# A change to a kernel

A Trainium2 kernel in raw Bass. Each change is traced through the code before it is run; then its result is given, and at the end why.

## The inputs

From the reference program:

~~~python
kernel_name = 'mk_conv_attn_hybrid_d4_conv_nchw512_r4_70652c'
~~~

The reference program's inputs, by name, type and shape:

~~~text
x: float32 [16, 128, 28, 28]
L0_conv_first_factor: float32 [32, 128]
L0_conv_core_tensor: float32 [32, 32, 3, 3]
L0_conv_last_factor: float32 [128, 32]
L0_conv_bias: float32 [128]
L1_conv_w_sieve1: float32 [128, 128]
L1_conv_w_sieve2: float32 [128, 128]
L1_conv_w_source: float32 [128, 128]
L1_conv_w_lin: float32 [128, 128]
L2_attn_Wq: float32 [128, 128]
L2_attn_Wk: float32 [128, 128]
L2_attn_Wv: float32 [128, 128]
L2_attn_Wo: float32 [128, 128]
L2_ffn_Ws: float32 [128, 8]
L2_ffn_bs: float32 [8]
L2_ffn_W1: float32 [8, 128, 512]
L2_ffn_b1: float32 [8, 512]
L2_ffn_W2: float32 [8, 512, 128]
L2_ffn_b2: float32 [8, 128]
L3_attn_w_qkv: float32 [128, 384]
L3_attn_b_qkv: float32 [384]
L3_attn_w_out: float32 [128, 128]
L3_attn_b_out: float32 [128]
L3_ffn_gate_weight: float32 [16, 128]
L3_ffn_w1: float32 [16, 512, 128]
L3_ffn_w2: float32 [16, 128, 512]
~~~

## The kernel

This version passes the check below. Parts that the changes do not touch are left out, as marked.

~~~python
import numpy as np
import concourse.bass as bass
from concourse import mybir
from contextlib import ExitStack
fp32 = mybir.dt.float32
bf16 = mybir.dt.bfloat16
i32 = mybir.dt.int32
ALU = mybir.AluOpType
ACT = mybir.ActivationFunctionType
AX = mybir.AxisListType
P = 128
B = 16
HW = 28
S = HW * HW
# ... lines 15 to 20 left out
        self.eng, self.sem, self.first, self.per_turn, self.n = eng, sem, first, per_turn, 0
    def link(self, ins):
        self.n += 1
        ins.then_inc(self.sem, 1)
        self.eng.wait_ge(self.sem, self.first + self.n)
    def done(self):
        assert self.n == self.per_turn, (self.n, self.per_turn)
class Mem:
# ... lines 29 to 31 left out
    def sb(self, name, shape, dt=fp32):
        return self.stack.enter_context(self.nc.sbuf_tensor(f"{self.stage}_{name}", shape, dt))
    def ps(self, name, shape, dt=fp32):
        return self.stack.enter_context(self.nc.psum_tensor(f"{self.stage}_{name}", shape, dt))
    def sem(self, name):
        self.sems.append(self.nc.alloc_semaphore(f"{self.stage}_{name}"))
        return self.sems[-1]
# ... lines 39 to 42 left out
def conv_stage(nc, a, R):
# ... lines 44 to 46 left out
    with ExitStack() as stack:
        m = Mem(nc, stack, "conv")
        ft3 = m.sb("ft3", [P, KW, RQ])
        core = m.sb("core", [RQ, KW, KW * RQ])
# ... lines 51 to 111 left out
        def run(eng, turn):
            turn(0, None, None)
            turn(1, 0, None)
            with eng.Fori(0, PAIRS - 1) as i:
                for j in range(2):
                    turn(2 * i + j + 2, 2 * i + j + 1, 2 * i + j)
            turn(None, B - 1, B - 2)
            turn(None, None, B - 1)
# ... lines 120 to 258 left out
MROWS = 3
# ... lines 260 to 264 left out
SEG = 256
# ... lines 266 to 268 left out
def checkerboard(t, dst_t):
    pairs = [(t[:, 0:SEG], dst_t[:, 0:SEG])]
# ... lines 271 to 277 left out
def attn_inputs(nc, a, R, qd, kd, vd, names, dilated):
    heads, dim = (D_HEADS, D_DIM) if dilated else (A_HEADS, A_DIM)
    chunks = D_CHUNKS if dilated else [(c * P, P) for c in range(S // P)]
    with ExitStack() as stack:
# ... lines 282 to 331 left out
        def run(eng, norm, project):
            norm(0, True)
            with eng.Fori(0, PAIRS - 1) as i:
                for j in two:
                    project(2 * i + j, i, j, lambda: norm(2 * i + j + 1, False))
            project(B - 2, PAIRS - 1, 0, lambda: norm(B - 1, False))
            project(B - 1, PAIRS - 1, 1, lambda: None)
# ... lines 339 to 531 left out
class Turn:
    def __init__(self, e, lo=None, half=None):
        self.e, self.lo, self.half = e, e if lo is None else lo, e // 2 if half is None else half
    @staticmethod
    def looped(i, c):
        return Turn(2 * i + c, c, i + c // 2)
    def plus(self, n):
        return Turn(self.e + n, self.lo + n, self.half + (self.lo + n) // 2 - self.lo // 2)
    @property
    def side(self):
        return self.lo % 2
    def wait(self, eng, sem, f):
        if f(self.lo) > 0:
            eng.wait_ge(sem, f(self.e))
class Pipeline:
    def __init__(self, steps, rotate, images, older=False):
        self.images = images
# ... lines 549 to 556 left out
        self.first = [0, count(self.of[-1])]
        self.first.append(self.first[1] + count(self.of[0]))
        self.first.append(self.first[2] + count(self.of.get(1, self.of["mid"])))
        self.per_turn = count(self.of["mid"])
    def base(self, lo, e):
# ... lines 562 to 565 left out
        return self.first[3] + self.per_turn * (e - 2) if lo < self.images else self.base(2, e - 1) + sum(
            x[0] in self.rotate for x in self.of[self.images - 1])
    def turn(self, t):
        out, n = [], 0
        for x in self.of.get(t.lo, self.of["mid"]):
            if x[0] in self.rotate:
                out.append((x, self.base(t.lo, t.e) + n, (self.base(t.lo, t.lo) + n) % 2, self.base(t.lo, t.lo) + n))
                n += 1
# ... lines 574 to 589 stand in the diff
TOK = 112
NCH = S // TOK
FF = 512
class Experts:
    def __init__(self, experts, picks):
# ... lines 595 to 598 left out
        self.rows = self.n * REGION + self.spare * TILE
GELU = Experts(8, 1)
SILU = Experts(16, 2)
NEWTON = 3
class Links(Chain):
    def link(self, ins):
        self.n += 1
        ins.then_inc(self.sem, 1)
    def ready(self):
        if self.n:
            self.eng.wait_ge(self.sem, self.first + self.n)
class Router:
    def __init__(self, nc, m, a, R, ex, weight, bias, xs, keep, ident=None):
        self.nc, self.a, self.R, self.ex, self.xs = nc, a, R, ex, xs
        self.weight, self.bias = weight, bias
        E, K = ex.n, ex.picks
        self.place, self.region = keep["place"], keep["region"]
        self.posa, self.gates, self.gates_t = keep.get("posa"), keep.get("gates"), keep.get("gates_t")
# ... lines 617 to 620 left out
        self.before = m.sb("r_before", [TOK, P], bf16)
        self.ones = m.sb("r_ones", [TOK, P], bf16)
        self.rev = m.sb("r_rev", [P, E])
        if K == 1:
            self.lbias = m.sb("r_lbias", [P, E])
        else:
# ... lines 627 to 633 stand in the diff
        self.lg = m.sb("r_lg", [TOK, NCH, E])
        self.eq = m.sb("r_eq", [TOK, NCH, E])
        self.sc = m.sb("r_sc", [TOK, NCH, E])
        self.oh = m.sb("r_oh", [TOK, K, NCH, E])
        self.ohb = m.sb("r_ohb", [TOK, NCH, E], bf16)
        self.slot = m.sb("r_slot", [TOK, NCH, E])
# ... lines 640 to 650 left out
        self.den = m.sb("r_den", [TOK, NCH])
        if K == 2:
            self.w1 = m.sb("r_w1", [TOK, NCH])
# ... lines 654 to 666 stand in the diff
        self.s_xt = m.sem("r_rows_ready")
        self.s_oh = m.sem("r_picks_ready")
# ... lines 669 to 688 left out
    def sp_setup(self, sp):
        E = self.ex.n
        loads = [(self.center[:], self.a["center"]), (self.w[:], self.a[self.weight]), (self.xc[:, 0, :], self.a["before"]),
                 (self.rev[:], self.a[f"rev{E}"]), (self.place[0][:], self.a[f"region{E}"])]
        if self.ex.picks == 1:
# ... lines 694 to 712 stand in the diff
    def dve_setup(self, dve):
        dve.wait_ge(self.s_w, self.WEIGHTS)
# ... lines 715 to 720 left out
    def dve_rows(self, dve, im, rot):
        nc, E = self.nc, self.ex.n
        im.wait(dve, self.s_xt, lambda e: e)
        im.wait(dve, self.s_cs, lambda e: self.PLACE_LINKS * e)
# ... lines 725 to 736 left out
    def dve_picks(self, dve, im):
        nc, E, K = self.nc, self.ex.n, self.ex.picks
        ch = Links(dve, self.s_ch, self.PICK_LINKS * im.e, self.PICK_LINKS)
        lg, oh = self.lg, self.oh
# ... lines 741 to 749 left out
        if K == 1:
# ... lines 751 to 754 left out
            ch.link(nc.vector.tensor_tensor(lg[:], self.eq[:], self.each(self.lbias), ALU.add))
        else:
            ch.ready()
            ch.link(nc.vector.tensor_tensor(lg[:], self.raw[:], self.over(self.rstd[:]), ALU.mult))
        yield
        for k in range(K):
            src = lg if k == 0 else self.lg2
            ch.ready()
            ch.link(nc.vector.tensor_reduce(self.top[:, k, :], src[:], AX.X, ALU.max))
            yield
            ch.ready()
            ch.link(nc.vector.tensor_tensor(self.eq[:], src[:], self.over(self.top[:, k, :]), ALU.is_equal))
# ... lines 767 to 771 left out
            ch.link(nc.vector.tensor_reduce(self.best[:], self.sc[:], AX.X, ALU.max))
            yield
            ch.ready()
            ch.link(nc.vector.tensor_tensor(oh[:, k], self.sc[:], self.over(self.best[:]), ALU.is_equal))
            yield
            if k < K - 1:
                ch.ready()
                ch.link(nc.vector.scalar_tensor_tensor(self.lg2[:], oh[:, 0], -3e38, lg[:], ALU.mult, ALU.add))
                yield
        ch.ready()
        if K == 1:
            nc.vector.tensor_copy(self.ohb[:], oh[:, 0]).then_inc(self.s_oh, 1)
            nc.vector.tensor_tensor(self.df[:], lg[:], self.over(self.top[:, 0, :]), ALU.subtract).then_inc(self.s_df, 1)
        else:
            nc.vector.tensor_tensor(self.ohb[:], oh[:, 0], oh[:, 1], ALU.add).then_inc(self.s_oh, 1)
# ... lines 787 to 790 left out
        ch = Links(dve, self.s_cs, self.PLACE_LINKS * im.e, self.PLACE_LINKS)
# ... lines 792 to 819 left out
        nc, E = self.nc, self.ex.n
# ... lines 821 to 832 left out
        nc, E = self.nc, self.ex.n
# ... lines 834 to 854 left out
    def dve_gates(self, dve, im, ch):
# ... lines 856 to 874 left out
        ch.link(nc.vector.tensor_tensor(self.eq[:], self.oh[:, 0], self.over(self.w1[:]), ALU.mult))
        yield
        ch.ready()
        ch.link(nc.vector.tensor_tensor(self.sc[:], self.oh[:, 1], self.over(self.w2[:]), ALU.mult))
# ... lines 879 to 881 left out
    def pe_gate(self, pe, im, rot):
        pe.wait_ge(self.s_gate, im.e + 1)
        for c in range(NCH):
# ... lines 885 to 900 stand in the diff
        self.nc.gpsimd.memset(self.hold[:], 0.0).then_inc(self.s_hold, 1)
    def pool_scatter(self, pool, im, n):
# ... lines 903 to 908 left out
        pool.indirect_dma_start(self.xs, bass.IndirectOffsetOnAxis(ap=self.posi[im.side][:, k, c:c + 1], axis=0),
# ... lines 910 to 913 left out
def route_tail(nc, a, ex, xs, table, keep, stage, early, s_early, positions=None, counts=None):
    E, K, NT = ex.n, ex.picks, ex.tiles
# ... lines 916 to 918 left out
    with ExitStack() as stack:
# ... lines 920 to 942 left out
        pt = m.ps("turned", [P, BANK])
# ... lines 944 to 951 left out
        with nc.Block() as block:
            @block.sync
            def _(sp):
# ... lines 955 to 962 left out
                for e in range(E):
                    row = sp.value_load(fill[0:1, e:e + 1], min_val=0, max_val=E * REGION - TILE)
                    sp.dma_start(xs[bass.ds(row, TILE), :], zrow[:]).then_inc(s_zero, 16)
# ... lines 966 to 1015 left out
def attention(nc, a, R, qd, kd, vd):
    HEADS4 = 4
    FULL = S // P
    LEFT = S - 32
    UI = 4 * (FULL * HEADS4 + 1)
    PH = UI // 4
    BPH = FULL + 1
    BUN = 4 * BPH
    NP = 20
# ... lines 1025 to 1066 left out
    pipe = Pipeline(steps, ("max", "turn", "compact", "den", "add"), B)
    def image_of(t, x):
        late = (x[0] == "weigh" and weigh_after(x[1]) >= UI) or x == ("take", 3) or x[0] in ("compact", "den", "add")
        return t.plus(-1) if late else t
    with ExitStack() as stack:
# ... lines 1072 to 1080 left out
        pick = m.sb("pick", [P, 16], bf16)
# ... lines 1082 to 1102 left out
        rot = [m.ps(f"rot{b}", [P, 2, BANK]) for b in two]
# ... lines 1104 to 1109 left out
        s_free = m.sem("rot_free")
# ... lines 1111 to 1125 left out
        with nc.Block() as block:
            @block.sync
            def _(sp):
                def load(img, g):
# ... lines 1130 to 1133 left out
                def load_v(img):
                    sp.dma_start(v[img.side][:, :, :].rearrange("k c n -> k (c n)"),
                                 vd[0][bass.ds(img.e, 1), :, :].rearrange("b k n -> (b k) n")).then_inc(s_vl[img.side], 16)
# ... lines 1137 to 1142 left out
                def do(t):
                    nxt = t.plus(1)
                    if t.lo < 0:
                        load_v(nxt)
                    for (x, pos, b, lo) in pipe.turn(t):
                        if x == ("load", 0) and t.lo < B - 1:
                            t.wait(sp, s_o, lambda e: 4 * e)
                            load_v(nxt)
                        if x[0] == "turn":
                            g = x[1]
                            img = nxt if g == 0 else t
                            sp.wait_ge(s_free, pos + 1)
                            for r in range(MROWS):
                                sp.dma_start(q[img.side][g][QROWS + r:QROWS + r + 1, :, :],
                                             mt[g][4 * r:4 * r + 4, :]).then_inc(s_mr[g], 16)
                        if x[0] == "load" and t.lo < B - 2:
# ... lines 1159 to 1165 stand in the diff
                nc.gpsimd.memset(zero[:], 0.0).then_inc(s_zero, 1)
                pool.wait_ge(s_zero, 1)
                pool.wait_ge(s_w, WEIGHTS)
                def do(t):
                    for (x, pos, b, lo) in pipe.turn(t):
                        im = image_of(t, x)
                        if x[0] == "max" and x[1] in (GM - 1, NMX - 1):
                            g = x[1] // GM
                            pool.wait_ge(s_free, pos + 1)
                            ch = Chain(pool, s_ch, 8 * (t.e + 1) + 4 * g, 4)
                            ch.link(nc.gpsimd.tensor_tensor(mx[:, g, FULL, :], mxl[:, g:g + 1].broadcast_to([P, HEADS4]), own[:], ALU.mult))
                            ch.link(nc.gpsimd.tensor_tensor(neg_rest[:, 0], zero[:], mx[:, g], ALU.subtract))
                            ch.link(nc.gpsimd.tensor_tensor(mp[g][:, :, 0, :], neg_rest[:, 0], zero[:], ALU.add))
                            ch.link(nc.gpsimd.tensor_tensor(neg_rest[:, 1], neg_rest[:, 0], mp[g][:, :, 0, :], ALU.subtract))
                            ch.done()
                            nc.gpsimd.tensor_tensor(mp[g][:, :, 1, :], neg_rest[:, 1], zero[:], ALU.add).then_inc(s_mp, 1)
                            pool.wait_ge(s_mp, 4 * (t.e + 1) + 2 * g + 1)
                            nc.gpsimd.tensor_tensor(mp[g][:, :, 2, :], neg_rest[:, 1], mp[g][:, :, 1, :], ALU.subtract).then_inc(s_mp, 1)
                        if x == ("take", 3):
                            pool.wait_ge(s_o, 4 * im.e + 4)
                            im.wait(pool, s_oc, lambda e: e)
                            for g in two:
                                nc.gpsimd.tensor_tensor(o_part[:, g, :], o[g][:], side_of[:, g:g + 1].broadcast_to([P, S]), ALU.mult).then_inc(s_op, 1)
                            pool.wait_ge(s_op, 2 * im.e + 2)
                            nc.gpsimd.tensor_tensor(o_both[:], o_part[:, 0, :], o_part[:, 1, :], ALU.add).then_inc(s_oc, 1)
                pipe.run(pool, do)
            @block.tensor
            def _(pe):
                def do(t):
                    nxt = t.plus(1)
                    for (x, pos, b, lo) in pipe.turn(t):
                        im = image_of(t, x)
                        if lo is not None and lo >= 2:
                            pe.wait_ge(s_free, pos - 1)
                        if x[0] == "score":
# ... lines 1201 to 1206 left out
                            t.wait(pe, s_ex, lambda e: UI * e + bank_left_by(t.side, n) + 1)
# ... lines 1208 to 1230 left out
                        if x[0] == "turn":
# ... lines 1232 to 1235 left out
                            rows = rot[b][0:MROWS * 4, 0, 0:FULL * P // 2].bitcast(bf16)
                            for c in range(FULL):
                                nc.tensor.transpose(rows[:, c * P:(c + 1) * P], mp[g][:, c, :, :].rearrange("k p h -> k (p h)"), ident[:])
                            nc.tensor.matmul(rot[b][0:MROWS * 4, 1, 0:16], mp[g][:, FULL, :, :].rearrange("k p h -> k (p h)"), pick[:], start=True, stop=True).then_inc(s_fill, 1)
                        if x[0] == "weigh":
# ... lines 1241 to 1245 left out
                            if c == 0:
                                t.wait(pe, s_o, lambda e: 4 * e + n // BPH)
# ... lines 1248 to 1259 left out
                        if x[0] == "den":
                            pe.wait_ge(s_free, pos_rec + 1)
# ... lines 1262 to 1265 left out
                        if x[0] == "add":
                            pe.wait_ge(s_free, pos_on + 1)
# ... lines 1268 to 1272 left out
            def _(act):
                def do(t):
                    for (x, pos, b, lo) in pipe.turn(t):
                        im = image_of(t, x)
                        if x[0] == "score":
                            n = x[1]
                            last = (n - NP) // PH * BPH + (n - NP) % PH // HEADS4
                            if (n - NP) % PH % HEADS4 == 0:
                                t.wait(act, s_av, lambda e: BUN * e + last + 1)
                            act.wait_ge(s_sc, UI * t.e + n + 1)
                            nc.scalar.activation(e_[:, n % NP, :], sbank[(n + t.side) % 3][:, 0:HS], ACT.Exp, scale=A_DIM ** -0.5).then_inc(s_ex, 1)
                        if x[0] == "take":
                            ph = x[1]
                            act.wait_ge(s_av, BUN * im.e + BPH * (ph + 1))
                            if ph == 0:
                                im.wait(act, s_oc, lambda e: e)
                            nc.scalar.activation(o[ph // 2][:, ph % 2 * HS:(ph % 2 + 1) * HS], acc[:, 0:HS], ACT.Copy).then_inc(s_o, 1)
# ... lines 1290 to 1298 left out
            def _(dve):
# ... lines 1300 to 1303 left out
                def do(t):
                    nxt, prv = t.plus(1), t.plus(-1)
                    for (x, pos, b, lo) in pipe.turn(t):
                        if x == ("turn", 0):
                            nxt.wait(dve, s_mr[0], lambda e: 16 * MROWS * e)
                        if x == ("turn", 1):
                            t.wait(dve, s_mr[1], lambda e: 16 * MROWS * e)
                        if lo is not None:
                            dve.wait_ge(s_fill, pos + 1)
                        if x[0] == "max":
                            g, i = divmod(x[1], GM)
                            into = mx[:, g, i // HEADS4, i % HEADS4:i % HEADS4 + 1] if i < GM - 1 else mxl[:, g:g + 1]
                            nc.vector.tensor_reduce(into, rot[b][:, :, 0:HS], AX.XY, ALU.max).then_inc(s_free, 1)
                        if x[0] == "turn":
                            nc.vector.tensor_copy(mt[x[1]][:, 0:FULL * P], rot[b][0:MROWS * 4, 0, 0:FULL * P // 2].bitcast(bf16))
                            nc.vector.tensor_copy(mt[x[1]][:, FULL * P:S], rot[b][0:MROWS * 4, 1, 0:16]).then_inc(s_free, 1)
                        if x[0] == "compact":
                            nc.vector.reciprocal(rec[:], rot[b][:, 0, 0:BLK]).then_inc(s_free, 1)
                        if x[0] == "den":
                            dve.wait_ge(s_oc, prv.e + 1)
                            nc.vector.tensor_tensor(halves(on[:]), rot[b][:, :, 0:HS], halves(o_both[:]), ALU.mult).then_inc(s_free, 1)
                        if x[0] == "add":
                            r = halves(R[:, prv.e, :])
                            nc.vector.tensor_tensor(r, rot[b][:, :, 0:HS], r, ALU.add).then_inc(s_free, 1)
                pipe.run(dve, do)
OWN = 2 * SEG + 16
def dilated_inputs(nc, a, R, qd, kd, vd):
    with ExitStack() as stack:
# ... lines 1332 to 1373 left out
        def run(eng, norm, project):
            norm(0, True)
            with eng.Fori(0, PAIRS - 1) as i:
                for j in two:
                    project(2 * i + j, i, j, lambda: norm(2 * i + j + 1, False))
            project(B - 2, PAIRS - 1, 0, lambda: norm(B - 1, False))
            project(B - 1, PAIRS - 1, 1, lambda: None)
        with nc.Block() as block:
            @block.sync
            def _(sp):
# ... lines 1384 to 1390 left out
                with sp.Fori(0, PAIRS) as i:
                    for j in two:
# ... lines 1393 to 1400 left out
                        sp.dma_start(vd[1][bass.ds(img, 1), :, :].rearrange("b k n -> (b k) n"), v16[j][:]).then_inc(s_stored[j], 16)
# ... lines 1402 to 1540 left out
def dilated_attention(nc, a, R, qd, kd, vd, xs, keep):
    NP = 16
# ... lines 1543 to 1552 left out
    def steps(finish, exps, maxima, older):
        out = []
        def score(n):
            if exps:
                out.append(("score", n))
            for gr in range(GROUPS):
                if (exps and 8 * gr + 10 == n) or (finish and 8 * gr + 10 - D_UN == n):
                    out.append(("weigh", gr))
                if (exps and 8 * gr + 13 == n) or (finish and 8 * gr + 13 - D_UN == n):
                    out.append(("take", gr))
        for h in range(D_HEADS):
            score(2 * h)
            if maxima:
                out.append(("max", h))
            score(2 * h + 1)
            if maxima and h == 9:
# ... lines 1569 to 1593 stand in the diff
    with ExitStack() as stack:
        m = Mem(nc, stack, "dil")
        two = range(2)
# ... lines 1597 to 1606 left out
        mask_max = m.sb("mask_max", [16, 256])
        mask_exp = m.sb("mask_exp", [16, 256])
        q = [[m.sb(f"q{s}{g}", [D_KR, 8, OWN], bf16) for g in two] for s in two]
        k_ = [[m.sb(f"k{s}{g}", [D_KR, 8, OWN], bf16) for g in two] for s in two]
        v = [m.sb(f"v{s}", [P, 4, D_HEADS * (D_DIM + 1)]) for s in two]
        v16 = [m.sb(f"v16_{s}", [P, V16]) for s in two]
        e_ = m.sb("exps", [P, NP, BANK])
        e16 = m.sb("exps16", [P, 256])
        sm = m.sb("masked_scores", [16, 256])
        mx = m.sb("mx", [P, D_HEADS, 4])
        mx16 = m.sb("mx16", [16, D_HEADS])
        neg_rest = m.sb("neg_rest", [P, 2, 4, 8])
        neg16 = m.sb("neg16", [16, 2, D_HEADS])
        zero = m.sb("zero", [P, 4, 8])
        mp = [m.sb(f"mp{b}", [P, 4, MROWS, 8], bf16) for b in two]
# ... lines 1622 to 1633 left out
        rot = [m.ps(f"rot{b}", [P, 2, BANK]) for b in two]
# ... lines 1635 to 1643 left out
        s_free = m.sem("rot_free")
        s_sc = m.sem("scores_ready")
        s_ex = m.sem("exps_ready")
        s_e16 = m.sem("exps16_ready")
        s_mx16 = m.sem("mx16_ready")
# ... lines 1649 to 1657 left out
        router = Router(nc, m, a, R, SILU, "L3_router", None, xs, keep, ident32)
        WEIGHTS = 16 * 9
        with nc.Block() as block:
            @block.sync
            def _(sp):
                def load(img, g):
# ... lines 1664 to 1667 left out
                def load_v(img):
                    sp.dma_start(v[img.side][:, :, :].rearrange("k c n -> k (c n)"),
                                 vd[0][bass.ds(img.e, 1), :, :].rearrange("b k n -> (b k) n")).then_inc(s_vl[img.side], 16)
                    sp.dma_start(v16[img.side][0:16, :], vd[1][bass.ds(img.e, 1), :, :].rearrange("b k n -> (b k) n")).then_inc(s_vl[img.side], 16)
                sp.wait_ge(s_zp, 1)
                sp.wait_ge(s_z, 1)
                load(Turn(0), 0)
                load(Turn(0), 1)
                for dst, name in ((wo, "L3_wo"), (b_out, "L3_bo"), (den_c, "L3_den_c"), (den_b, "L3_den_b"), (side_of, "L3_side"), (ones16, "L3_ones16"),
                                  (ident32, "ident"), (mask_max, "mask_max"), (mask_exp, "mask_exp")):
                    sp.dma_start(dst[:], a[name]).then_inc(s_w, 16)
                load(Turn(1), 0)
                load(Turn(1), 1)
                router.sp_setup(sp)
                def do(t):
                    nxt = t.plus(1)
                    if t.lo < 0:
                        load_v(nxt)
                    for (x, pos, b, lo) in pipe.turn(t):
                        if x == ("load", 0) and t.lo < B - 1:
# ... lines 1688 to 1699 stand in the diff
                            g = x[1]
                            img = nxt if g == 0 else t
                            sp.wait_ge(s_free, pos + 1)
                            for r in range(MROWS):
                                sp.dma_start(q[img.side][g][QROWS + r:QROWS + r + 1, :, :], mt[g][8 * r:8 * r + 8, :]).then_inc(s_mr[g], 16)
                        if x[0] == "load" and t.lo < B - 2:
                            g = x[1]
# ... lines 1707 to 1713 stand in the diff
                for g in two:
                    nc.gpsimd.memset(k_[1][g][0:QROWS, :, :].bitcast(fp32), 0.0)
# ... lines 1716 to 1718 left out
                router.pool_setup(pool)
                pool.wait_ge(s_zp, 1)
                pool.wait_ge(s_w, WEIGHTS)
                def do(t):
                    n = 6 * (t.e + 1)
                    for (x, pos, b, lo) in pipe.turn(t):
                        im = image_of(t, x)
# ... lines 1726 to 1734 left out
                        if x[0] == "max" and x[1] in (7, 15):
                            g = x[1] // 8
                            pool.wait_ge(s_free, pos + 1)
# ... lines 1738 to 1742 left out
                        if x[0] == "scatter":
                            router.pool_scatter(pool, im, x[1])
                        if x[0] == "max16":
                            pool.wait_ge(s_mx16, t.e + 2)
                            split(0, mx16[:, :].rearrange("k (g h) -> k g h", g=2), lambda r: neg16[:, r, :].rearrange("k (g h) -> k g h", g=2), lambda p: mp16[0:16, :, p, :], zero[0:16, 0:2, :])
                        if x[0] == "take":
                            gr = x[1]
                            pool.wait_ge(s_o, 4 * im.e + gr + 1)
                            if gr == 0:
                                im.wait(pool, s_oc, lambda e: 3 * e)
                            if gr >= 2:
                                pool.wait_ge(s_oc, 3 * im.e + gr - 1)
                            nc.gpsimd.tensor_tensor(o_part[:, gr % 2, :], o[gr][:], side_of[:, gr:gr + 1].broadcast_to([P, BANK]), ALU.mult).then_inc(s_op, 1)
                            if gr >= 1:
# ... lines 1757 to 1763 stand in the diff
                def do(t):
                    nxt = t.plus(1)
                    for (x, pos, b, lo) in pipe.turn(t):
                        im = image_of(t, x)
                        if lo is not None and lo >= 2:
                            pe.wait_ge(s_free, pos - 1)
                        if x[0] == "score":
# ... lines 1771 to 1777 left out
                            t.wait(pe, s_ex, lambda e: D_UN * e + bank_left_by(k) + 1)
# ... lines 1779 to 1799 left out
                        if x[0] == "turn":
# ... lines 1801 to 1804 left out
                            rows = rot[b][0:MROWS * 8, 0, 0:SEG].bitcast(bf16)
# ... lines 1806 to 1808 left out
                        if x[0] == "weigh":
# ... lines 1810 to 1813 left out
                            im.wait(pe, s_o, lambda e: 4 * e + gr)
# ... lines 1815 to 1828 left out
                        if x[0] == "den":
                            pe.wait_ge(s_free, pos_rec + 1)
# ... lines 1831 to 1834 left out
                        if x[0] == "score16":
# ... lines 1836 to 1840 left out
                        if x[0] == "weigh16":
                            pe.wait_ge(s_e16, t.e + 1)
                            for part in two:
                                for gr in range(GROUPS):
                                    for j in range(4):
                                        h = 4 * gr + j
                                        lhs = v16[t.side][:, 32 * h:32 * h + 32] if part == 0 else ones16[:, gr, :]
                                        ins = nc.tensor.matmul(rot[b][32 * j:32 * j + 32, 0, 16 * part:16 * part + 16], lhs,
# ... lines 1849 to 1867 stand in the diff
                    pos16 = None
                    for (x, pos, b, lo) in pipe.turn(t):
                        im = image_of(t, x)
                        if x[0] == "score":
                            k = x[1]
                            if k % 8 == 0:
                                t.wait(act, s_av, lambda e: 4 * e + k // 8 - 1)
                            act.wait_ge(s_sc, D_UN * t.e + k + 1)
                            nc.scalar.activation(e_[:, k % NP, :], sbank[k % 3][:], ACT.Exp, scale=D_DIM ** -0.5).then_inc(s_ex, 1)
                        if x[0] == "soft":
                            router.act_soft(act, im)
                        if x[0] == "score16":
                            pos16 = pos
                        if x[0] == "exp16":
                            act.wait_ge(s_free, pos16 + 1)
                            t.wait(act, s_on16, lambda e: e)
                            nc.scalar.activation(e16[0:16, :], sm[:], ACT.Exp, scale=D_DIM ** -0.5).then_inc(s_e16, 1)
                        if x[0] == "take":
                            gr = x[1]
                            act.wait_ge(s_av, 4 * im.e + gr + 1)
                            if gr == 0:
                                im.wait(act, s_oc, lambda e: 3 * e)
                            nc.scalar.activation(o[gr][:], acc[:], ACT.Copy).then_inc(s_o, 1)
                act.wait_ge(s_z, 1)
                for s in two:
                    for g in two:
# ... lines 1894 to 1900 stand in the diff
                    nc.vector.memset(k_[0][g][0:QROWS, :, :].bitcast(fp32), 0.0)
                    nc.vector.memset(q[0][g][0:QROWS, :, :].bitcast(fp32), 0.0)
# ... lines 1903 to 1909 left out
                router.dve_setup(dve)
                def do(t):
                    nxt, prv = t.plus(1), t.plus(-1)
                    for (x, pos, b, lo) in pipe.turn(t):
                        if x[0] == "rows":
                            router.dve_router(dve, prv, rot[b])
                        if lo is not None:
                            if x[0] == "turn":
                                (nxt if x[1] == 0 else t).wait(dve, s_mr[x[1]], lambda e: 16 * MROWS * e)
                            dve.wait_ge(s_fill, pos + 1)
                        if x[0] == "max":
                            nc.vector.tensor_reduce(mx[:, x[1], :], rot[b][:, :, :].rearrange("k s (q n) -> k (s q) n", n=SEG), AX.X, ALU.max).then_inc(s_free, 1)
                        if x[0] == "max16":
                            t.wait(dve, s_e16, lambda e: e)
                            nc.vector.tensor_tensor(sm[:], rot[b][0:16, 0, 0:256], mask_max[:], ALU.add).then_inc(s_free, 1)
                            dve.wait_ge(s_free, pos + 1)
                            nc.vector.tensor_reduce(mx16[:], sm[:, :].rearrange("k (h n) -> k h n", n=16), AX.X, ALU.max).then_inc(s_mx16, 1)
                        if x[0] == "turn":
                            nc.vector.tensor_copy(mt[x[1]][:, 0:2 * SEG], rot[b][0:MROWS * 8, 0, 0:SEG].bitcast(bf16))
                            nc.vector.tensor_copy(mt[x[1]][:, 2 * SEG:OWN], rot[b][0:MROWS * 8, 1, 0:8].bitcast(bf16)).then_inc(s_free, 1)
                        if x[0] == "compact":
                            nc.vector.reciprocal(rec[:], rot[b][:, 0, 0:P]).then_inc(s_free, 1)
                        if x[0] == "den":
                            dve.wait_ge(s_oc, 3 * prv.e + 3)
                            nc.vector.tensor_tensor(on[:], rot[b][:, 0, :], o_sum[0][:], ALU.mult).then_inc(s_free, 1)
                        if x[0] == "score16":
                            nc.vector.tensor_tensor(sm[:], rot[b][0:16, 0, 0:256], mask_exp[:], ALU.add).then_inc(s_free, 1)
                        if x[0] == "weigh16":
# ... lines 1938 to 1941 left out
                            nc.vector.tensor_tensor(on16[:], rot[b][:, 0, 0:16], rec16[:], ALU.mult).then_inc(s_free, 1)
                            dve.wait_ge(s_free, pos + 1)
# ... lines 1944 to 1950 stand in the diff
                        if x[0] == "rows":
                            router.dve_rows(dve, prv, rot[b]).then_inc(s_free, 1)
                            pos_rows, picks = pos, router.dve_picks(dve, prv)
                        if x[0] == "pick":
                            if x[1] == router.ROOT:
                                dve.wait_ge(s_free, pos_rows + 1)
                            next(picks)
                        if x[0] == "ranks":
                            router.dve_ranks(dve, image_of(t, x), rot[b]).then_inc(s_free, 1)
                            pos_ranks, places = pos, router.dve_places(dve, image_of(t, x))
                        if x[0] == "place":
                            if x[1] == 0:
                                dve.wait_ge(s_free, pos_ranks + 1)
# ... lines 1964 to 1970 stand in the diff
        m = Mem(nc, stack, stage)
        two = range(2)
# ... lines 1973 to 1975 left out
        router = m.sb("router", [P, E])
        ident = m.sb("ident", [P, P])
        before32 = m.sb("before32", [TOK, P])
        before = m.sb("before", [TOK, P], bf16)
# ... lines 1980 to 1994 left out
        lg = [m.sb(f"lg{j}", [TOK, NCH, E]) for j in two]
# ... lines 1996 to 1999 left out
        oh = [m.sb(f"oh{j}", [TOK, K, NCH, E]) for j in two]
        ohb = [m.sb(f"ohb{j}", [TOK, NCH, E], bf16) for j in two]
        lg2 = m.sb("lg2", [TOK, NCH, E])
        df = [m.sb(f"df{j}", [TOK, NCH, E if K == 1 else 1]) for j in two]
        dfe = [m.sb(f"dfe{j}", [TOK, NCH, E if K == 1 else 1]) for j in two]
        den = m.sb("den", [TOK, NCH])
# ... lines 2006 to 2010 left out
        slot = m.sb("slot", [TOK, NCH, E])
        pick = m.sb("pick", [TOK, NCH, E])
# ... lines 2013 to 2036 left out
        pt = m.ps("turned", [P, 2, BANK])
# ... lines 2038 to 2069 left out
        def run(eng, norm, assign):
            norm(0, True)
            with eng.Fori(0, PAIRS - 1) as i:
                for j in two:
                    assign(2 * i + j, j, lambda: norm(2 * i + j + 1, False))
            assign(B - 2, 0, lambda: norm(B - 1, False))
            assign(B - 1, 1, lambda: None)
        with nc.Block() as block:
            @block.sync
            def _(sp):
# ... lines 2080 to 2098 left out
                for e in range(E):
                    row = sp.value_load(fill[0:1, e:e + 1], min_val=0, max_val=E * REGION - TILE)
                    sp.dma_start(xs[bass.ds(row, TILE), :], zrow[:]).then_inc(s_zero, 16)
# ... lines 2102 to 2206 left out
            def _(dve):
# ... lines 2208 to 2229 left out
                def assign(img, j, last):
# ... lines 2231 to 2248 left out
                    if K == 1:
                        nc.vector.tensor_copy(ohb[j][:], oh[j][:, 0]).then_inc(s_oh, 1)
                        nc.vector.tensor_tensor(df[j][:], lg[j][:], over(top[j][:, 0, :]), ALU.subtract).then_inc(s_df, 1)
                    else:
                        ch.link(nc.vector.scalar_tensor_tensor(lg2[:], oh[j][:, 0], -3e38, lg[j][:], ALU.mult, ALU.add))
                        first_max(lg2[:], top[j][:, 1, :], oh[j][:, 1])
                        nc.vector.tensor_tensor(ohb[j][:], oh[j][:, 0], oh[j][:, 1], ALU.add).then_inc(s_oh, 1)
# ... lines 2256 to 2333 left out
        self.lo = c if i is None else c + UNROLL
# ... lines 2335 to 2347 left out
def first_tiles(sp, ex, table, xs, x, s_x):
    for t in range(AHEAD):
        row = sp.value_load(table[0:1, 0, t:t + 1], min_val=0, max_val=ex.rows - TILE)
        sp.dma_start(x[t][:], xs[bass.ds(row, TILE), :]).then_inc(s_x[t], 16)
def move_tiles(sp, ex, t, table, xs, x, s_x, s_px):
# ... lines 2353 to 2358 left out
    sp.dma_start(x[q][:], xs[bass.ds(row, TILE), :]).then_inc(s_x[q], 16)
def experts_gelu(nc, a, xs, ys, table, w1, w2, s_early):
    ex = GELU
    E, NT = ex.n, ex.tiles
    NX = 4
    with ExitStack() as stack:
# ... lines 2365 to 2381 left out
        py = [m.ps(f"py{n}", [P, BANK]) for n in two]
# ... lines 2383 to 2397 left out
        with nc.Block() as block:
            @block.sync
            def _(sp):
# ... lines 2401 to 2407 left out
                def tile(t):
                    move_tiles(sp, ex, t, table, xs, x, s_x, s_px)
                    if t.lo >= 2:
                        sp.wait_ge(s_y, t.t - 1)
                        sp.dma_start(ys[bass.ds(t.t * TILE - 2 * TILE, TILE), :], y[t.lo % 2][:]).then_inc(s_st[t.lo % 2], 16)
# ... lines 2413 to 2517 left out
        s_t = m.sem("turned")
# ... lines 2519 to 2565 left out
    ex = SILU
    E, NT = ex.n, ex.tiles
# ... lines 2568 to 2574 left out
        only = m.sb("only", [P, E, E])
# ... lines 2576 to 2732 left out
def routed_gelu(nc, a, R):
    xs = nc.dram_tensor("gelu_rows", (GELU.rows, P), fp32, kind="Internal").ap()
# ... lines 2735 to 2745 left out
        route(nc, a, R, GELU, dict(w="L2_router", b="L2_router_b"), xs, table, "r1", early, s_early, positions=positions, gates=gates)
        experts_gelu(nc, a, xs, ys, table, w1, w2, s_early)
        combine(nc, a, R, ys, positions, gates)
def dilated_and_routed(nc, a, R, out):
    xs = nc.dram_tensor("silu_rows", (SILU.rows, P), fp32, kind="Internal").ap()
    gates_d = nc.dram_tensor("silu_gates", (SILU.n, B, S), fp32, kind="Internal").ap()
    with ExitStack() as stack:
# ... lines 2753 to 2758 left out
        gates_t = m.sb("gates_t", [SILU.n, B, S])
# ... lines 2760 to 2766 left out
def program(nc, a, out):
    with ExitStack() as stack:
        m = Mem(nc, stack, "main")
        R = m.sb("resid", [P, B, S])
# ... lines 2771 to 2774 left out
        attn_inputs(nc, a, R, qd, kd, (v1,), dict(w=["L2_wq", "L2_wk", "L2_wv"]), False)
# ... lines 2776 to 2778 left out
def layouts(v):
# ... lines 2780 to 2840 left out
    for ex in (GELU, SILU):
# ... lines 2842 to 2846 left out
        rows = ex.tiles // 2 if ex.tiles > P else ex.tiles
# ... lines 2848 to 2860 left out
~~~

## The check

Each version is built for the chip and then run in the instruction-level simulator with its race detector on. The run must end, and the outputs must be finite and agree with the reference within bounds. A version can fail by a data race, a semaphore race, a deadlock, NaN or inf, wrong values, a read of memory that it has not written, or a refusal by the build. The simulator fills memory that was never written with NaN and refuses most reads of bytes that still belong to an earlier tile.

## Change 1, to the kernel above

~~~diff
--- before.py
+++ after.py
@@ -574,16 +574,8 @@
             else:
                 out.append((x, None, None, None))
         return out
-    def run(self, eng, do, peel=1, lead=0):
-        last = self.images - 1
-        first = 1 + 2 * lead
-        for e in range(-1, first):
-            do(Turn(e))
-        pairs = (last - 1) // 2 - (peel - 1) - lead
-        with eng.Fori(0, pairs) as i:
-            for c in (first, first + 1):
-                do(Turn.looped(i, c))
-        for e in range(first + 2 * pairs, self.images + 1):
+    def run(self, eng, do):
+        for e in range(-1, self.images + 1):
             do(Turn(e))
 TILE = 128
 REGION = T + TILE
@@ -627,7 +619,6 @@
             self.ident = ident
             self.lg2 = m.sb("r_lg2", [TOK, NCH, E])
         self.hold = m.sb("r_hold", [P, 1])
-        self.image = m.sb("r_image", [P, S])
         self.xc = m.sb("r_xc", [TOK, NCH, P])
         self.xt = [m.sb(f"r_xt{j}", [TOK, NCH, P]) for j in two]
         self.raw = m.sb("r_raw", [TOK, NCH, E])
@@ -654,13 +645,13 @@
             self.w2 = m.sb("r_w2", [TOK, NCH])
             self.s_gd = m.sem("r_gates_stored")
             self.gate = m.sb("r_gate", [TOK, NCH, E])
+            self.turned = m.sb("r_gates_t", [E, S])
         self.posf = m.sb("r_posf", [TOK, K, NCH])
         self.posi = [m.sb(f"r_posi{j}", [TOK, K, NCH], i32) for j in two]
         self.s_w = m.sem("r_weights")
         self.s_set = m.sem("r_constants_set")
         self.s_wp = m.sem("r_router_product")
         self.s_wc = m.sem("r_router_centred")
-        self.s_im = m.sem("r_image_fetched")
         self.s_xc = m.sem("r_rows_centred")
         self.s_sq = m.sem("r_squares_ready")
         self.s_rs = m.sem("r_rstd_ready")
@@ -694,19 +685,14 @@
             loads.append((self.lbias[:], self.a[self.bias].broadcast_to([P, E])))
         for dst, src in loads:
             sp.dma_start(dst, src).then_inc(self.s_w, 16)
-    def sp_fetch(self, sp, im, s_free, pos):
-        src = self.R[:, bass.ds(im.e, 1), :].rearrange("p b s -> p (b s)")
-        sp.wait_ge(s_free, pos + 1)
-        sp.dma_start(self.image[:], src).then_inc(self.s_im, 16)
     def pe_rows(self, pe, im, rot):
         nc, E = self.nc, self.ex.n
         if im.lo == 0:
             pe.wait_ge(self.s_w, self.WEIGHTS)
             nc.tensor.matmul(rot[:, 0, 0:E], self.center[:], self.w[:], start=True, stop=True).then_inc(self.s_wp, 1)
             pe.wait_ge(self.s_wc, 1)
-        pe.wait_ge(self.s_im, 16 * (im.e + 1))
         for c in range(NCH):
-            tok = self.image[:, c * TOK:(c + 1) * TOK]
+            tok = self.R[:, im.e, c * TOK:(c + 1) * TOK]
             nc.tensor.matmul(rot[0:TOK, c // 4, c % 4 * P:(c % 4 + 1) * P], tok, self.center[:], start=True, stop=True)
             ins = nc.tensor.matmul(rot[0:TOK, 1, 3 * P + c * E:3 * P + (c + 1) * E], tok, self.wc[:], start=True, stop=True)
         return ins
@@ -885,16 +871,14 @@
             ins = self.nc.tensor.transpose(rot[0:self.ex.n, c // 4, c % 4 * TOK:(c % 4 + 1) * TOK], self.gate[:, c, :], self.ident[0:TOK, 0:TOK])
         return ins
     def dve_gate(self, dve, im, rot):
+        im.wait(dve, self.s_gd, lambda e: 16 * e)
         for b, cs in ((0, 4), (1, 3)):
-            ins = self.nc.vector.tensor_copy(self.image[0:self.ex.n, 4 * TOK * b:4 * TOK * b + cs * TOK], rot[0:self.ex.n, b, 0:cs * TOK])
+            ins = self.nc.vector.tensor_copy(self.turned[:, 4 * TOK * b:4 * TOK * b + cs * TOK], rot[0:self.ex.n, b, 0:cs * TOK])
         return ins
-    def dve_stored(self, dve, im):
-        if im.lo > 0:
-            dve.wait_ge(self.s_gd, 16 * im.e)
     def sp_gate(self, sp, im, s_free, pos):
-        dst = self.gates_t[:, bass.ds(im.e, 1), :].rearrange("e b s -> e (b s)")
+        dst = self.gates_t[:, im.e, :]
         sp.wait_ge(s_free, pos + 1)
-        sp.dma_start(dst, self.image[0:self.ex.n, :]).then_inc(self.s_gd, 16)
+        sp.dma_start(dst, self.turned[:]).then_inc(self.s_gd, 16)
     def sp_done(self, sp):
         sp.wait_ge(self.s_gd, 16 * B)
     def pool_setup(self, pool):
@@ -1159,7 +1143,7 @@
                             g = x[1]
                             sp.wait_ge(s_ex, UI * t.e + UI // 2 * (g + 1))
                             load(t.plus(2), g)
-                pipe.run(sp, do, peel=2)
+                pipe.run(sp, do)
             @block.gpsimd
             def _(pool):
                 nc.gpsimd.memset(zeros[:], 0.0)
@@ -1569,25 +1553,23 @@
                 out.append(("turn", 0))
             if exps and h == 2:
                 out.append(("turn", 1))
-            if maxima and h == 3:
+            if maxima and h == 6:
                 out.append(("max16",))
             if older:
                 out += route_steps(h, 2)
             if finish:
-                out += {4: [("compact",)], 6: [("den",)], 9: [("add",)], 10: [("fetch",)], 12: [("rows",)]}.get(h, [])
-                out += [("pick", n) for n in range(26) if 12 + n // 7 == h]
+                out += {4: [("compact",)], 6: [("den",)], 9: [("add",)], 11: [("rows",)]}.get(h, [])
+                out += [("pick", n) for n in range(26) if 11 + n // 6 == h]
             if older and not exps and h == D_HEADS - 1:
                 for n in range(D_HEADS):
                     out += route_steps(n, 1)
             if exps:
-                out += {7: [("score16",)], 9: [("load", 0)], 11: [("weigh16",)], 15: [("load", 1)]}.get(h, [])
-                if h == 9:
-                    out.append(("exp16",))
+                out += {5: [("score16",)], 7: [("exp16",)], 8: [("load", 0)], 10: [("weigh16",)], 15: [("load", 1)]}.get(h, [])
         return out
     pipe = Pipeline(steps, ("max", "max16", "turn", "compact", "den", "score16", "weigh16", "add", "rows", "ranks", "gate"), B, True)
     ROUTE_STEPS = ("ranks", "soft", "place", "gate", "store", "scatter")
     def image_of(t, x):
-        late = (x[0] in ("weigh", "take") and x[1] == 3) or x[0] in ("compact", "den", "add", "fetch", "rows", "pick")
+        late = (x[0] in ("weigh", "take") and x[1] == 3) or x[0] in ("compact", "den", "add", "rows", "pick")
         return t.plus(-x[-1] if x[0] in ROUTE_STEPS else -1 if late else 0)
     def bank_left_by(n):
         return n - 3 if n >= 3 else next(x for x in (-1, -2, -3) if (D_UN + x) % 3 == n)
@@ -1688,12 +1670,8 @@
                             t.wait(sp, s_o, lambda e: 4 * e)
                             t.wait(sp, s_on16, lambda e: e)
                             load_v(nxt)
-                        if x[0] == "add":
-                            pos_add = pos
                         if x[0] == "gate":
                             pos_gate = pos
-                        if x[0] == "fetch":
-                            router.sp_fetch(sp, image_of(t, x), s_free, pos_add)
                         if x[0] == "store":
                             router.sp_gate(sp, image_of(t, x), s_free, pos_gate)
                         if x[0] == "turn":
@@ -1707,7 +1685,7 @@
                             sp.wait_ge(s_ex, D_UN * t.e + D_UN // 2 * (g + 1))
                             sp.wait_ge(s_e16, t.e + 1)
                             load(t.plus(2), g)
-                pipe.run(sp, do, peel=2, lead=1)
+                pipe.run(sp, do)
                 router.sp_done(sp)
             @block.gpsimd
             def _(pool):
@@ -1757,7 +1735,7 @@
                                 pool.wait_ge(s_op, 4 * im.e + gr + 1)
                                 first = o_part[:, 0, :] if gr == 1 else o_sum[gr % 2][:]
                                 nc.gpsimd.tensor_tensor(o_sum[1 - gr % 2][:], first, o_part[:, gr % 2, :], ALU.add).then_inc(s_oc, 1)
-                pipe.run(pool, do, lead=1)
+                pipe.run(pool, do)
                 router.pool_done(pool)
             @block.tensor
             def _(pe):
@@ -1849,19 +1827,21 @@
                                                                e16[:, 16 * h:16 * h + 16], start=(gr == 0), stop=(gr == GROUPS - 1))
                             ins.then_inc(s_fill, 1)
                         if x[0] == "rows":
+                            pe.wait_ge(s_free, pos_add + 1)
                             router.pe_rows(pe, im, rot[b]).then_inc(s_fill, 1)
                         if x[0] == "ranks":
                             router.pe_ranks(pe, im, rot[b]).then_inc(s_fill, 1)
                         if x[0] == "gate":
                             router.pe_gate(pe, im, rot[b]).then_inc(s_fill, 1)
                         if x[0] == "add":
+                            pos_add = pos
                             pe.wait_ge(s_free, pos_on + 1)
                             pe.wait_ge(s_on16, im.e + 1)
                             parts = ((0, 0, 0, on[:, 0:SEG]), (0, SEG, 1, on[:, SEG:2 * SEG]), (1, 0, 2, on[:, SEG:2 * SEG]), (1, SEG, 0, on16[:]))
                             for bank, at, w, src in parts:
                                 ins = nc.tensor.matmul(rot[b][:, bank, at:at + (16 if (bank, at) == (1, SEG) else SEG)], wo[:, w, :], src, start=True, stop=True)
                             ins.then_inc(s_fill, 1)
-                pipe.run(pe, do, lead=1)
+                pipe.run(pe, do)
             @block.scalar
             def _(act):
                 def do(t):
@@ -1894,7 +1874,7 @@
                         ins = nc.scalar.activation(k_[s][g][QROWS:D_KR, :, :], zeros[QROWS:D_KR, 0:1].rearrange("p (h s) -> p h s", h=1).broadcast_to([MROWS, 8, OWN]),
                                                    ACT.Identity, bias=one[QROWS:D_KR, :])
                 ins.then_inc(s_ones, 1)
-                pipe.run(act, do, lead=1)
+                pipe.run(act, do)
             @block.vector
             def _(dve):
                 for g in two:
@@ -1944,7 +1924,6 @@
                             dve.sem_inc(s_on16, 1)
                         if x[0] == "add":
                             y = rot[b][:, :, :].rearrange("p c n -> p (c n)")
-                            router.dve_stored(dve, prv)
                             for dst, src in checkerboard(R[:, prv.e, :], y):
                                 ins = nc.vector.scalar_tensor_tensor(dst, src, b_out[:], dst, ALU.add, ALU.add)
                             ins.then_inc(s_free, 1)
@@ -1964,7 +1943,7 @@
                             next(places)
                         if x[0] == "gate":
                             router.dve_gate(dve, image_of(t, x), rot[b]).then_inc(s_free, 1)
-                pipe.run(dve, do, lead=1)
+                pipe.run(dve, do)
 def route(nc, a, R, ex, names, xs, table, stage, early, s_early, positions=None, gates=None, counts=None, gates_t=None):
     E, K = ex.n, ex.picks
     with ExitStack() as stack:
~~~

### Trace

1. The diff, hunk by hunk.
- `Pipeline.run` loses `peel`, `lead` and the Fori; `do(Turn(e))` now runs for e = -1..B on every engine.
- `r_image` [P, S] goes, and so does `s_im`; `r_gates_t` [E, S] arrives in the K == 2 branch.
- `sp_fetch` goes. `pe_rows` takes `tok` from `self.R[:, im.e, ...]` and loses its `s_im` wait.
- `dve_gate` waits on `s_gd` and writes `turned`; `dve_stored` goes; `sp_gate` uses a static index into `gates_t` and reads `turned`.
- The sync call of `attention` drops `peel=2`.
- Step order in `dilated_attention`: max16 moves h 3 to 6, rows 12 to 11, picks to `11 + n // 6`, score16 7 to 5, exp16 9 to 7, load 0 from 9 to 8, weigh16 11 to 10. fetch goes.
- The PE block records `pos_add` at add and waits `s_free >= pos_add + 1` at rows. The DVE add drops `dve_stored`. All dilated run calls drop `lead`.

2. `run`. Turns -1, 0, 1, ..., 15, 16 are visited. The old form with peel=1, lead=0 visited -1, 0, then 7 pairs covering 1..14, then 15, 16. The set is the same. `Turn(e)` gives lo = e, so `base(lo, e)` and the bank parity `base(t.lo, t.lo) % 2` are taken at the true turn. `wait` tests `f(self.lo) > 0` with lo = e, which drops a wait only when its threshold is zero or less. Every printed call that passed `peel` or `lead` is changed. Nothing fails here.

3. Space. `r_image` took 784 * 4 = 3136 bytes per partition; `r_gates_t` takes the same 3136 on a [16, 784] tile, since the width alone counts. Net growth is nil.

4. Does PE read R before the residual is written? DVE's add writes `R[:, prv.e, :]` through several `scalar_tensor_tensor` pieces, and only the last has `.then_inc(s_free, 1)`. PE now runs `pe.wait_ge(s_free, pos_add + 1)` before `pe_rows`, with image `t.plus(-1)`, the same as `prv`. `pos_add` is local to `do`; add (h = 9) precedes rows (h = 11) in each finish turn, so it is bound. The Trainium skill's page on PSUM states that VectorE's queue is strict FIFO, so the last piece's increment follows the earlier pieces. R for that image is not written again in the printed part of this stage. The operand is SBUF fp32 as `image` was, which is legal as stationary data. Ordered.

5. `turned`. DVE writes it after `im.wait(dve, self.s_gd, lambda e: 16 * e)`: image 0 no wait, image 1 needs 16, image 15 needs 240. SP stores after `s_free >= pos_gate + 1` and adds 16 per image. In the last turn (t = 16) images 14 and 15 both go through; DVE gate 15 waits for 240, which the store of 14 brings, and SP reaches that store before the store of 15. The body of `route_steps` is left out, so gate before store in one pass rests on `pos_gate` as printed. No cycle shows. The fetch into `image` is gone, which together with the new `s_gd` wait in `dve_gate` covers the loss of `dve_stored`.

6. The new step order. For a turn with exps and maxima the relevant steps in old order were: h = 3 max16, h = 7 score16, h = 9 exp16, h = 11 weigh16. In new order: h = 5 score16, h = 6 max16, h = 7 exp16, h = 10 weigh16. So max16 now falls between score16 and exp16. Do these share a buffer? The single buffer `sm` [16, 256] has these accesses:
- DVE max16 writes it: `nc.vector.tensor_tensor(sm[:], rot[b][0:16, 0, 0:256], mask_max[:], ALU.add)`, then reduces it.
- DVE score16 writes it: `nc.vector.tensor_tensor(sm[:], rot[b][0:16, 0, 0:256], mask_exp[:], ALU.add).then_inc(s_free, 1)`.
- ACT exp16 reads it: `nc.scalar.activation(e16[0:16, :], sm[:], ACT.Exp, ...).then_inc(s_e16, 1)`.

7. Is max16's write held behind exp16's read? Its guard is `t.wait(dve, s_e16, lambda e: e)`. `s_e16` rises by one per exp16, so after turn e's exp16 it is e + 1.
- Turn -1: maxima only, no score16, no guard needed.
- Turn 0: score16 writes `sm` for image 0. max16 comes next with f(0) = 0, so no wait at all; it overwrites `sm` with the masked maxima scores of image 1. ACT's exp16 for image 0 has yet to read.
- Turn 5: the guard is `s_e16 >= 5`, met by turn 4's exp16; turn 5's exp16 would bring 6.
- Turn 14: the guard is 14, again one short of the 15 needed.
In the old order the same guard sufficed, because the last exp16 before max16 was the previous turn's.

8. Might another wait order them? Before its write, DVE also waits `s_fill >= pos + 1`, which is PE's fill for max16. PE issues that after `s_free >= pos - 1`, a DVE semaphore, and after scores up to 2 * 6 or so, gated by `s_ex`, which counts score exponentials and not exp16. ACT's exp16 sits later in ACT's queue, after the exponentials of scores 14 and 15 at h = 7. So nothing PE needs for max16 depends on exp16. On the other side, ACT waits `s_free >= pos16 + 1`, which is score16's count only. It is satisfied before max16 writes and also after. Neither direction is ordered.

9. Consequence in values. When max16 wins, exp16 uses image 1's scores with `mask_max` in place of image 0's with `mask_exp`, so finite wrong attention for the sixteen tail positions would follow. The conflict of accesses exists whichever wins. No hang follows: max16 finishes and exp16 still increments.

10. Remaining moves. weigh16 at h = 10 waits `s_e16 >= t.e + 1` on PE, with exp16 at h = 7, fine. load 0 on SP waits for both `s_ex` and `s_e16 >= t.e + 1`, fine. Picks run 11 + 25 // 6 = 15, so all 26 fit in h 11..15, and rows precedes pick 0 at h = 11. PE's score16 and the use of `mp16` are left out, so nothing is claimed there.

11. Weighing. The unrolled run, the direct read of R and the `turned` buffer hold. The fault is max16 placed between score16 and exp16 with a guard one image too low: DVE's write of `sm` and ACT's read of `sm` are unordered from turn 0 on. The race detector should report it before outputs are compared; wrong values are the second candidate.

Verdict before the run: it fails with a data race (chance of passing: 4 in 100).

### Result

The version failed with a data race.

~~~text
RaceCondition: Single-core race (core 0)
READ(dil_masked_scores) without proper synchronization with prior op WRITE(dil_masked_scores) which is DVE instruction #2582, but this READ is only synchronized with DVE instructions through #2581.
Prior Instruction I-31919 : DVE TensorTensor wait:S[dil_rot_filled]>=28 out=[dt.float32@dil_masked_scores_set:[[256, 16], [1, 256]]] in=[dt.float32@dil_rot1_set:[[1024, 16], [1, 256]], dt.float32@dil_mask_max_set:[[256, 16], [1, 256]]] op=AluOpType.add  update:S[dil_rot_free]++1
Current Instruction I-30571 : ACT Activation wait:S[dil_rot_free]>=26 out=[dt.float32@dil_exps16_set:[[256, 16], [1, 256]]] in=[dt.float32@dil_masked_scores_set:[[256, 16], [1, 256]], 0, 0.3535533905932738, 0] func=ActivationFunctionType.Exp  update:S[dil_exps16_ready]++1
~~~

## Trying a fix

Steps 6 to 8 found this fault: DVE #2582, with dil_mask_max, writes sm, while exp16's s_free >= 26 covers only #2581. Raising the guard would deadlock: exp16 follows score 15, which follows max 7's need of max16's release. Hence max16 must precede score16; h == 3 does it.

~~~diff
--- before.py
+++ after.py
@@ -1554,5 +1554,5 @@
             if exps and h == 2:
                 out.append(("turn", 1))
-            if maxima and h == 6:
+            if maxima and h == 3:
                 out.append(("max16",))
             if older:
~~~

Every turn now runs max16, score16, exp16, so nothing rewrites sm before ACT reads it. The guard s_e16 >= e again names the last exp16, and turn 1 at h 2 and max 7 at h 7 keep their old order around max16. The other moves stay. The risk is a hidden fault in the left-out lines: picks starting at h 11 beside the route steps, or score16 at h 5. Success is more likely than not. Chance of passing: 82 in 100.

The patched version passed the check.

The pass confirms that the race is gone with `max16` back at `h == 3`; the patched version was not run on a chip. It cures the fault and gives up only that step's later place. "Every turn" is too wide: turn -1 has no `score16`, the last exponential turn no `max16`. "Must precede" is too strong: a separate scratch tile also parts the accesses. The deadlock needs `den`, so it starts after turn 0. The wait `s_free >= 26` itself reaches only `score16`'s add, since `max` 6 releases its bank between that add and `max16`. ACT's order up to `max` 6 comes through PE, which waits for `s_free >= 27` before `max` 7 and issues score 15 after it.

## Why change 1 failed

A buffer may be rewritten only when the write is ordered after every read of the value it replaces. With `max16` between `score16` and `exp16`, that read is this turn's `exp16`. The rule comes from the code and the message. Before the change, `max16` at h = 3 met a guard that counted exactly the last reader, and DVE issued `score16` after it. The Trainium skill's architecture page calls unsynchronised access by two engines a real hazard, so in turn 0 a chip could exponentiate the wrong masked scores; not run. In turns 1 to 14 the wrong scores are certain by the code: with `den` between `max16` and `max` 7, PE waits for `max16`'s release before `max` 7 and score 15, and ACT issues `exp16` after that score's exponential.

The trace in hindsight. The forecast was right. Steps 6 and 7 decided it, and both hold: the list of accesses to `sm`, then the guard recounted turn by turn. Step 8 rested partly on left-out PE lines for max16; the result bears it out for the reported pair, which is turn 0's. Its close, "Neither direction is ordered", and step 11's "unordered from turn 0 on" are false for turns 1 to 14, where `max16`'s write is ordered before `exp16`'s read and the fault is a lost value instead of a race. Step 5 rested on the left-out body of `route_steps`. Step 4's order of DVE pieces before the last increment leans on the FIFO statement. The failing run stopped at this race, but the patched version keeps the direct read of `R`, `turned` and the unrolled `run`, so the check accepts them together with the other moved steps. Step 9's wrong values were not seen in a run.

To carry over. When a schedule edit moves a step that reuses a scratch buffer, list every write and read of that buffer in the new order and recount each guard for the current turn, since a threshold of `e` covers only the previous turn's reader.
